# A change to a kernel

A Trainium2 kernel in Tile. Each change is traced through the code before it is run; then its result is given, and at the end why.

## The reference

~~~python
import numpy as np
import jax
import jax.numpy as jnp
def _softmax(x, axis=-1):
    return jax.nn.softmax(x, axis=axis)
def _gelu(x):
    return jax.nn.gelu(x, approximate=True)
def _silu(x):
    return jax.nn.silu(x)
def _sigmoid(x):
    return jax.nn.sigmoid(x)
def _layernorm(x, axis=-1, eps=1e-05):
    m = jnp.mean(x, axis=axis, keepdims=True)
    v = jnp.var(x, axis=axis, keepdims=True)
    return (x - m) / jnp.sqrt(v + eps)
def _scatter_add(tgt, idx, src, axis=0):
    return tgt.at[idx].add(src)
def _segment_sum(src, seg, n):
    return jax.ops.segment_sum(src, seg, n)
kernel_name = 'mk_adaln_d1_jaxref_r8_97f226'
def setup_inputs(seed: int=0):
    np.random.seed(seed)
    _w = jnp.asarray
    def _L0_attn_setup():
        import jax, jax.numpy as jnp
        import numpy as np
        LR = 0.001
        def _mlp(params, h):
            W1, b1, W2, b2 = params
            return jax.nn.silu(h @ W1 + b1) @ W2 + b2
        key = jax.random.key(seed)
        ks = jax.random.split(key, 6)
        B, S, D = (8, 256, 128)
        sc = 1.0 / np.sqrt(D)
        x = jax.random.normal(ks[0], (B, S, D), dtype=jnp.float32)
        W_Q = jax.random.normal(ks[1], (D, D), dtype=jnp.float32) * sc
        W_KV = jax.random.normal(ks[2], (D, 2 * D), dtype=jnp.float32) * sc
        W1 = jax.random.normal(ks[3], (D, D), dtype=jnp.float32) * sc
        b1 = jnp.zeros((D,), dtype=jnp.float32)
        W2 = jax.random.normal(ks[4], (D, D), dtype=jnp.float32) * sc
        b2 = jnp.zeros((D,), dtype=jnp.float32)
        return {'x': x, 'W_Q': W_Q, 'W_KV': W_KV, 'W1': W1, 'b1': b1, 'W2': W2, 'b2': b2}
    _L0_attn_in = _L0_attn_setup()
    def _L0_ffn_setup():
        import jax, jax.numpy as jnp
        import numpy as np
        import math
        D_MODEL, D_FF, N_EXPERTS, TOP_K, N_SHARED = (128, 512, 8, 2, 1)
        B, T = (4, 128)
        SCALE = 1.0 / math.sqrt(N_SHARED + TOP_K / N_EXPERTS)
        key = jax.random.key(seed)
        ks = jax.random.split(key, 10)
        s1 = 1.0 / math.sqrt(D_MODEL)
        s2 = 1.0 / math.sqrt(D_FF)
        return {'x': jax.random.normal(ks[0], (B, T, D_MODEL), dtype=jnp.float32), 'w_router': jax.random.normal(ks[1], (N_EXPERTS, D_MODEL), dtype=jnp.float32) * s1, 'W1': jax.random.normal(ks[2], (N_EXPERTS, D_FF, D_MODEL), dtype=jnp.float32) * s1, 'b1': jax.random.normal(ks[3], (N_EXPERTS, D_FF), dtype=jnp.float32) * 0.02, 'W2': jax.random.normal(ks[4], (N_EXPERTS, D_MODEL, D_FF), dtype=jnp.float32) * s2, 'b2': jax.random.normal(ks[5], (N_EXPERTS, D_MODEL), dtype=jnp.float32) * 0.02, 'Ws1': jax.random.normal(ks[6], (D_FF, D_MODEL), dtype=jnp.float32) * s1, 'bs1': jax.random.normal(ks[7], (D_FF,), dtype=jnp.float32) * 0.02, 'Ws2': jax.random.normal(ks[8], (D_MODEL, D_FF), dtype=jnp.float32) * s2, 'bs2': jax.random.normal(ks[9], (D_MODEL,), dtype=jnp.float32) * 0.02}
    _L0_ffn_in = _L0_ffn_setup()
    _L0_c = _w((lambda *s: np.random.randn(*s).astype(np.float32) * 0.05)(4, 128))
    _L0_wmod = _w((lambda *s: np.random.randn(*s).astype(np.float32) * 0.05)(128, 6 * 128) * 128 ** (-0.5))
    _d = {'L0_attn_x': _L0_attn_in['x'], 'L0_attn_W_Q': _L0_attn_in['W_Q'], 'L0_attn_W_KV': _L0_attn_in['W_KV'], 'L0_attn_W1': _L0_attn_in['W1'], 'L0_attn_b1': _L0_attn_in['b1'], 'L0_attn_W2': _L0_attn_in['W2'], 'L0_attn_b2': _L0_attn_in['b2'], 'L0_ffn_w_router': _L0_ffn_in['w_router'], 'L0_ffn_W1': _L0_ffn_in['W1'], 'L0_ffn_b1': _L0_ffn_in['b1'], 'L0_ffn_W2': _L0_ffn_in['W2'], 'L0_ffn_b2': _L0_ffn_in['b2'], 'L0_ffn_Ws1': _L0_ffn_in['Ws1'], 'L0_ffn_bs1': _L0_ffn_in['bs1'], 'L0_ffn_Ws2': _L0_ffn_in['Ws2'], 'L0_ffn_bs2': _L0_ffn_in['bs2'], 'L0_c': _L0_c, 'L0_wmod': _L0_wmod}
    _x0 = _d['L0_attn_x']
    _d['L0_attn_x'] = jax.random.normal(jax.random.fold_in(jax.random.key(seed), 1), (4, 1024, 128), dtype=_x0.dtype)
    del _x0
    return _d
def reference(L0_attn_x, L0_attn_W_Q, L0_attn_W_KV, L0_attn_W1, L0_attn_b1, L0_attn_W2, L0_attn_b2, L0_ffn_w_router, L0_ffn_W1, L0_ffn_b1, L0_ffn_W2, L0_ffn_b2, L0_ffn_Ws1, L0_ffn_bs1, L0_ffn_Ws2, L0_ffn_bs2, L0_c, L0_wmod):
    def _L0_attn_ref(x, W_Q, W_KV, W1, b1, W2, b2):
        import jax, jax.numpy as jnp
        import numpy as np
        LR = 0.001
        def _mlp(params, h):
            W1, b1, W2, b2 = params
            return jax.nn.silu(h @ W1 + b1) @ W2 + b2
        kv = x @ W_KV
        k, v = jnp.split(kv, 2, axis=-1)
        k = jnp.swapaxes(k, 0, 1)
        v = jnp.swapaxes(v, 0, 1)
        def loss_fn(params, k_t, v_t):
            return jnp.mean((_mlp(params, k_t) - v_t) ** 2)
        def step(params, kvt):
            k_t, v_t = kvt
            g = jax.grad(loss_fn)(params, k_t, v_t)
            new_params = tuple((p - LR * gp for p, gp in zip(params, g)))
            return (new_params, None)
        params, _ = jax.lax.scan(step, (W1, b1, W2, b2), (k, v))
        q = x @ W_Q
        return _mlp(params, q)
    def _L0_ffn_ref(x, w_router, W1, b1, W2, b2, Ws1, bs1, Ws2, bs2):
        import jax, jax.numpy as jnp
        import numpy as np
        import math
        D_MODEL, D_FF, N_EXPERTS, TOP_K, N_SHARED = (128, 512, 8, 2, 1)
        B, T = (4, 128)
        SCALE = 1.0 / math.sqrt(N_SHARED + TOP_K / N_EXPERTS)
        logits = jnp.einsum('btd,ed->bte', x, w_router)
        probs = jax.nn.softmax(logits, axis=-1)
        vals, idx = jax.lax.top_k(probs, TOP_K)
        gates = jnp.sum(jax.nn.one_hot(idx, N_EXPERTS, dtype=x.dtype) * vals[..., None], axis=-2)
        hs = jax.nn.gelu(jnp.einsum('btd,fd->btf', x, Ws1) + bs1)
        acc = jnp.einsum('btf,df->btd', hs, Ws2) + bs2
        h = jax.nn.gelu(jnp.einsum('btd,efd->btef', x, W1) + b1)
        y = jnp.einsum('btef,edf->bted', h, W2) + b2
        acc = acc + jnp.einsum('bted,bte->btd', y, gates)
        return SCALE * acc
    x = L0_attn_x
    mod = (_silu(L0_c) @ L0_wmod).reshape(L0_c.shape[0], 6, 1, -1)
    sa, ca, ga, sb, cb, gb = (mod[:, 0], mod[:, 1], mod[:, 2], mod[:, 3], mod[:, 4], mod[:, 5])
    ga = (2 * (ga >= 0) - 1) * jnp.maximum(jnp.abs(ga), 0.25)
    gb = (2 * (gb >= 0) - 1) * jnp.maximum(jnp.abs(gb), 0.25)
    h = _layernorm(x, axis=-1) * (1 + ca) + sa
    x = x + ga * _L0_attn_ref(h, L0_attn_W_Q, L0_attn_W_KV, L0_attn_W1, L0_attn_b1, L0_attn_W2, L0_attn_b2)
    h = _layernorm(x, axis=-1) * (1 + cb) + sb
    x = x + gb * _L0_ffn_ref(h, L0_ffn_w_router, L0_ffn_W1, L0_ffn_b1, L0_ffn_W2, L0_ffn_b2, L0_ffn_Ws1, L0_ffn_bs1, L0_ffn_Ws2, L0_ffn_bs2)
    return x
_drawn_inputs = setup_inputs
def setup_inputs(seed=0):
    import zlib
    import numpy as np
    out = dict(_drawn_inputs(seed))
    spreads = {'L0_attn_b1': (0.0, 0.558), 'L0_attn_b2': (0.0, 0.332)}
    factors = {'L0_attn_W_KV': 8.0,
     'L0_ffn_b1': 42.401,
     'L0_ffn_b2': 28.111,
     'L0_ffn_bs1': 8.0,
     'L0_ffn_bs2': 8.0}
    for name, (base, spread) in spreads.items():
        noise = np.random.default_rng([zlib.crc32(name.encode()), seed]).standard_normal(out[name].shape)
        drawn = base * np.exp(spread * noise) if base else spread * noise
        out[name] = jnp.asarray(drawn.astype(out[name].dtype))
    for name, factor in factors.items():
        out[name] = (out[name] * factor).astype(out[name].dtype)
    return out
~~~

## The kernel

This version passes the check below. Parts that the changes do not touch are left out, as marked.

~~~python
import math
from contextlib import ExitStack
import concourse.bass as bass
import concourse.tile as tile
from concourse import mybir
from concourse.bass import ts
from concourse.masks import make_identity
from concourse._compat import with_exitstack
F32 = mybir.dt.float32
AF = mybir.ActivationFunctionType
ALU = mybir.AluOpType
AX = mybir.AxisListType
PSUM = bass.MemoryType.PSUM
DRAM = bass.MemoryType.DRAM
P = 128
# ... lines 16 to 20 left out
def kernel_body(
# ... lines 22 to 26 left out
    w1: bass.AP,
    b1: bass.AP,
    w2: bass.AP,
    w2t: bass.AP,
    b2: bass.AP,
# ... lines 32 to 43 left out
):
    nc = tc.nc
    B, S, D = x.shape
    NE = e_b2.shape[0]
    NFC = e_w1t.shape[2] // P
    NX = NE + 1
    NCH = S // P
    NT = B * NCH
    BLK = 4
    NBLK = NT // BLK
    BT = BLK * P
    NTOK = NT * P
# ... lines 56 to 66 stand in the diff
    wpool = ctx.enter_context(tc.tile_pool(name="wpool", bufs=1))
    big = ctx.enter_context(tc.tile_pool(name="big", bufs=1))
    hpool = ctx.enter_context(tc.tile_pool(name="hpool", bufs=1))
    ct_sb = const.tile([P, B], F32, name="ct_sb")
    nc.sync.dma_start(ct_sb, c_t)
    wmod_sb = const.tile([P, 6, D], F32, name="wmod_sb")
# ... lines 73 to 76 left out
    def tok(ap, j):
        b, i = j // half, j % half
        return ap[b, i * BT:(i + 1) * BT, :].rearrange("(c p) d -> p c d", p=P)
    for j in order:
        nc.sync.dma_start(x_sb[:, ts(j, BLK), :], tok(x, j))
    wq_sb = const.tile([P, D], F32, name="wq_sb")
# ... lines 83 to 100 stand in the diff
    sw2 = const.tile([P, NFC, D], F32, name="sw2")
    eb1 = const.tile([P, NX, NFC], F32, name="eb1")
    eb2 = const.tile([P, D], F32, name="eb2")
    nc.vector.memset(eb2, 0.0)
    nc.gpsimd.dma_start(sw1, s_w1t)
    nc.gpsimd.dma_start(sw2, s_w2t)
# ... lines 107 to 110 left out
    ident = const.tile([P, P], F32, name="ident")
    make_identity(nc, ident)
    ones = const.tile([P, P], F32, name="ones")
    nc.vector.memset(ones, 1.0)
    halves = const.tile([P, 2], F32, name="halves")
    nc.vector.memset(halves[:, 0:1], 1.0)
    nc.vector.memset(halves[:, 1:2], 0.5)
    before = const.tile([P, WIN + ADV, B], F32, name="before")
    nc.gpsimd.memset(before, -ALPHA)
    nc.gpsimd.affine_select(
        out=before, in_=before, compare_op=ALU.is_gt, fill=0.0, base=0,
# ... lines 122 to 127 stand in the diff
    for e in range(NE):
        nc.vector.memset(desc[:, :, e:e + 1], float(NE - e))
    mod = const.tile([P, 6, B], F32, name="mod")
    gb_rep = const.tile([P, B, D], F32, name="gb_rep")
    sc_rep = const.tile([P, B, D], F32, name="sc_rep")
    sh_rep = const.tile([P, B, D], F32, name="sh_rep")
    with tc.tile_pool(name="mtmp", bufs=2) as mt, tc.tile_pool(
        name="mps", bufs=1, space=PSUM
    ) as mps:
        sc = mt.tile([P, B], F32, name="sc")
        nc.scalar.activation(sc, ct_sb, AF.Silu)
# ... lines 139 to 141 left out
        nc.vector.tensor_copy(mod, pm)
        for m in (1, 4):
            nc.vector.tensor_scalar_add(mod[:, m, :], mod[:, m, :], 1.0)
        for m in (2, 5):
            g = mod[:, m, :]
            sgn = mt.tile([P, B], F32, name="sgn")
            nc.vector.tensor_scalar(sgn, g, 0.0, 2.0, ALU.is_ge, ALU.mult)
            mag = mt.tile([P, B], F32, name="mag")
            nc.vector.tensor_scalar(mag, g, -1.0, None, ALU.mult)
            nc.vector.tensor_tensor(mag, mag, g, ALU.max)
            nc.vector.tensor_scalar(mag, mag, 0.25, SCALE if m == 5 else 1.0, ALU.max, ALU.mult)
            nc.vector.scalar_tensor_tensor(g, sgn, -1.0, mag, ALU.add, ALU.mult)
        for m, dst in ((5, gb_rep), (4, sc_rep), (3, sh_rep)):
            pg = mps.tile([P, B, D], F32, name="pg", bufs=2)
            for b in range(B):
                dg = mt.tile([P, P], F32, name="dg")
                nc.vector.tensor_scalar(dg, ident, mod[:, m, b:b + 1], None, ALU.mult)
                nc.tensor.matmul(pg[:, b, :], lhsT=ones, rhs=dg, start=True, stop=True)
            nc.vector.tensor_copy(dst, pg)
    mv = const.tile([P, NT, 2], F32, name="mv")
    rstd = const.tile([P, NT], F32, name="rstd")
# ... lines 163 to 167 left out
    def ln_rstd(j0, j1):
        r = rstd[:, j0 * BLK:j1 * BLK]
        nc.scalar.activation(r, mv[:, j0 * BLK:j1 * BLK, 1], AF.Sqrt, bias=eps_sb)
        nc.vector.reciprocal(r, r)
    def ln_apply(pool, psum, j, shift, scale, dst):
        b = j // half
        pt = psum.tile([P, BT], F32, name="pt", bufs=2)
        for i in range(BLK):
            c = j * BLK + i
            xh = pool.tile([P, D], F32, name="xh", bufs=4)
            nc.vector.tensor_scalar(
                xh, x_sb[:, c, :], mv[:, c, 0:1], rstd[:, c:c + 1], ALU.subtract, ALU.mult
            )
            nc.tensor.transpose(pt[:, ts(i, P)], xh, ident)
        nc.scalar.activation(
            dst, pt, AF.Identity, bias=mod[:, shift, b:b + 1], scale=mod[:, scale, b:b + 1]
        )
    hT = hpool.tile([P, NBLK, BT], F32, name="hT")
    with tc.tile_pool(name="scanbig", bufs=1) as sbig, tc.tile_pool(
        name="kdram", bufs=1, space=DRAM
    ) as kdp:
        kT = sbig.tile([P, S, B], F32, name="kT")
        vT = sbig.tile([P, S, B], F32, name="vT")
# ... lines 191 to 196 stand in the diff
            name="a_ps", bufs=2, space=PSUM
        ) as aps:
            for j in order:
                ln_stats(ap_, j)
                ln_rstd(j, j + 1)
            for j in order:
                b, s0 = j // half, (j % half) * BT
                ln_apply(ap_, aps, j, 0, 1, hT[:, j, :])
                for n in range(3):
                    pk = aps.tile([P, BT], F32, name="pk", bufs=3)
                    w = wq_sb if n == 2 else wkv_sb[:, ts(n, D)]
                    nc.tensor.matmul(pk, lhsT=w, rhs=hT[:, j, :], start=True, stop=True)
                    if n == 0:
                        nc.vector.tensor_copy(kT[:, s0:s0 + BT, b], pk)
                    elif n == 1:
                        nc.scalar.copy(vT[:, s0:s0 + BT, b], pk)
                    else:
                        nc.scalar.copy(qT[:, j, :], pk)
                pr = aps.tile([P, BLK, D], F32, name="pr", bufs=2)
                for i in range(BLK):
                    nc.tensor.matmul(
                        pr[:, i, :], lhsT=hT[:, j, ts(i, P)], rhs=wkv_sb[:, 0:D],
                        start=True, stop=True,
                    )
# ... lines 221 to 241 stand in the diff
            name="s_ps", bufs=1, space=PSUM
        ) as sps, tc.manual_schedule():
# ... lines 244 to 295 stand in the diff
                nc.gpsimd.tensor_tensor(ch[:, :, 0:n], cur, old, ALU.subtract)
                nc.gpsimd.tensor_tensor(
                    sq[:, 0, :, 0:n], ch[:, :, 0:n], ch[:, :, 0:n], ALU.mult
                )
                nc.gpsimd.tensor_tensor(sq[:, 1, :, 0:n], cur, cur, ALU.mult)
                for k in range(2):
# ... lines 302 to 435 stand in the diff
        ) as fps:
            worst = fp.tile([P, 4], F32, name="worst")
            nc.vector.tensor_reduce(
                worst, sums.rearrange("p k v q -> p (k v) q"), AX.X, ALU.max
            )
            pf = fps.tile([1, 4, P], F32, name="pf")
            for k in range(4):
                nc.tensor.transpose(pf[:, k, :], worst[:, k:k + 1], ident)
            top = fp.tile([1, 4], F32, name="top")
            nc.vector.tensor_reduce(top, pf, AX.X, ALU.max)
            ok = fp.tile([1, 2], F32, name="ok")
            nc.vector.scalar_tensor_tensor(
                ok, top[:, 2:4], TOL * TOL / NG, top[:, 0:2], ALU.mult, ALU.is_ge
            )
            nc.vector.tensor_tensor(ok[:, 0:1], ok[:, 0:1], ok[:, 1:2], ALU.mult)
# ... lines 451 to 457 stand in the diff
                with tc.For_i(0, S, 1) as t:
                    kt = op_.tile([P, B], F32, name="kt")
                    nc.vector.tensor_copy(kt, kT[:, bass.ds(t, 1), :].rearrange("p s b -> p (s b)"))
# ... lines 461 to 467 stand in the diff
                    nc.scalar.activation(t1, pz, AF.Tanh, bias=u[:, D + 1:D + 2], scale=0.5)
                    m1 = op_.tile([P, B], F32, name="m1")
                    nc.vector.scalar_tensor_tensor(m1, a1, 1.0, t1, ALU.subtract, ALU.mult)
# ... lines 471 to 480 stand in the diff
                        nc.tensor.transpose(pt1[:, k, :], src, ident)
                    r1 = op_.tile([B, 4, D + 1], F32, name="r1")
# ... lines 483 to 489 stand in the diff
                    nc.tensor.matmul(pu1[:, 0:D], lhsT=r1[:, 0, 0:D], rhs=z1, start=True, stop=True)
                    nc.tensor.matmul(
                        pu1[:, D:D + 2], lhsT=z1, rhs=halves[0:B, :], start=True, stop=True
                    )
                    pv1 = ops.tile([P, 2 * D + 1], F32, name="pv1")
                    nc.tensor.matmul(
                        pv1[:, 0:D], lhsT=r1[:, 1, 0:D], rhs=r1[:, 3, 0:D], start=True, stop=True
                    )
                    nc.tensor.matmul(
# ... lines 499 to 520 stand in the diff
                    nc.tensor.transpose(pyt[:, i, :], yg[:, ts(i, P)], ident)
                xs = x_sb[:, ts(j, BLK), :]
                nc.vector.tensor_tensor(xs, pyt, xs, ALU.add)
                ln_stats(bp, j)
    ln_rstd(0, NBLK)
# ... lines 526 to 538 left out
    with tc.tile_pool(name="r_sb", bufs=1) as rp, tc.tile_pool(
        name="r_ps", bufs=2, space=PSUM
    ) as rps:
        pl = rps.tile([P, NT, NE], F32, name="pl", bufs=1)
        for j in range(NBLK):
            b = j // half
            pt = rps.tile([P, BT], F32, name="pt")
            xh = rp.tile([P, BLK, D], F32, name="xh", bufs=2)
            for i in range(BLK):
                c = j * BLK + i
                nc.vector.tensor_scalar(
                    xh[:, i, :], x_sb[:, c, :], mv[:, c, 0:1], rstd[:, c:c + 1],
                    ALU.subtract, ALU.mult,
                )
                nc.tensor.transpose(pt[:, ts(i, P)], xh[:, i, :], ident)
            nc.scalar.activation(
                hT[:, j, :], pt, AF.Identity, bias=mod[:, 3, b:b + 1], scale=mod[:, 4, b:b + 1]
            )
            hr = rp.tile([P, BLK, D], F32, name="hr", bufs=2)
            nc.gpsimd.tensor_tensor(
                hr, xh, sc_rep[:, b:b + 1, :].to_broadcast([P, BLK, D]), ALU.mult
            )
            nc.gpsimd.tensor_tensor(
                hr, hr, sh_rep[:, b:b + 1, :].to_broadcast([P, BLK, D]), ALU.add
# ... lines 563 to 580 left out
        nc.vector.tensor_tensor(pr, pl, wide(mx), ALU.subtract)
        nc.scalar.activation(pr, pr, AF.Exp)
        sm = row("sm")
        nc.vector.tensor_reduce(sm, pr, AX.X, ALU.add)
        nc.vector.reciprocal(sm, sm)
        nc.vector.tensor_tensor(pr, pr, wide(sm), ALU.mult)
        left = pr
        for k in range(TOP_K):
            top = gate[:, k, :]
            nc.vector.tensor_reduce(top, left, AX.X, ALU.max)
            nc.vector.tensor_tensor(hit[k], left, wide(top), ALU.is_equal)
            nc.vector.tensor_tensor(hit[k], hit[k], desc.to_broadcast([P, NT, NE]), ALU.mult)
            nc.vector.tensor_reduce(mx, hit[k], AX.X, ALU.max)
            nc.vector.tensor_tensor(hit[k], hit[k], wide(mx), ALU.is_equal)
            if k + 1 < TOP_K:
                left = full("left")
                nc.vector.scalar_tensor_tensor(left, hit[k], -4.0, pr, ALU.mult, ALU.add)
        taken = full("taken")
        nc.vector.tensor_tensor(taken, hit[0], hit[1], ALU.add)
        nc.vector.tensor_tensor(gpad[:, :, 0:NE], pr, taken, ALU.mult)
    with tc.tile_pool(name="i_sb", bufs=1) as ip, tc.tile_pool(
        name="e_sb", bufs=2
    ) as ep, tc.tile_pool(name="e_ph", bufs=3, space=PSUM) as eph, tc.tile_pool(
        name="e_py", bufs=2, space=PSUM
    ) as epy, tc.tile_pool(name="e_pt", bufs=2, space=PSUM) as ept, tc.tile_pool(
        name="e_pi", bufs=1, space=PSUM
    ) as epi, tc.manual_schedule():
        def small(name, shape, dtype=F32):
            return ip.tile([P, *shape], dtype, name=name)
        ramp = small("ramp", [P], I32)
        nc.gpsimd.iota(ramp, pattern=[[1, P]], base=0, channel_multiplier=0)
# ... lines 612 to 614 left out
        nc.gpsimd.iota(
            row_i, pattern=[[1, TOP_K], [TOP_K * P, NT]], base=1, channel_multiplier=TOP_K
# ... lines 617 to 620 left out
        nc.gpsimd.iota(edge_i, pattern=[[P, NT]], base=0, channel_multiplier=0)
# ... lines 622 to 625 left out
        nc.gpsimd.affine_select(
            out=tri, in_=tri, compare_op=ALU.is_gt, fill=0.0, base=0, pattern=[[1, P]],
# ... lines 628 to 635 left out
        nc.vector.tensor_tensor(taken, hit[0], hit[1], ALU.add)
        nc.vector.tensor_copy(from_(cum[0], 0), taken)
        at, d = 0, 1
        while d < NT:
            nc.vector.tensor_tensor(
                from_(cum[1 - at], 0), from_(cum[at], 0), from_(cum[at], d), ALU.add
            )
            at, d = 1 - at, 2 * d
        inc = from_(cum[at], 0)
# ... lines 645 to 647 left out
        excl = from_(cum[1 - at], 0)
        nc.vector.tensor_tensor(excl, inc, taken, ALU.subtract)
# ... lines 650 to 660 left out
        nc.vector.tensor_reduce(tiles, over, AX.X, ALU.add)
        h0 = NE // 2
        nc.vector.tensor_copy(ends[0][:, h0:h0 + NE], tiles)
        at, d = 0, 1
        while d < NE:
            nc.vector.tensor_tensor(
                ends[1 - at][:, h0:h0 + NE], ends[at][:, h0:h0 + NE],
                ends[at][:, h0 - d:h0 - d + NE], ALU.add,
            )
            at, d = 1 - at, 2 * d
        end = ends[at][:, h0:h0 + NE]
        first_ = small("first", [NE])
        nc.vector.tensor_tensor(first_, end, tiles, ALU.subtract)
        off = small("off", [NE])
        nc.vector.scalar_tensor_tensor(
            off, first_, float(P), cnt[:, 0, :], ALU.mult, ALU.add
        )
        nc.vector.tensor_tensor(
            excl, excl, off.unsqueeze(1).to_broadcast([P, NT, NE]), ALU.add
        )
        place = small("place", [TOP_K, NT])
        for k in range(TOP_K):
            nc.vector.tensor_tensor(hit[k], hit[k], excl, ALU.mult)
            nc.vector.tensor_reduce(place[:, k, :], hit[k], AX.X, ALU.add)
# ... lines 685 to 691 left out
        nc.vector.scalar_tensor_tensor(loc, til, -float(P), place, ALU.mult, ALU.add)
# ... lines 693 to 698 left out
        nc.vector.tensor_reduce(whose, past, AX.X, ALU.add)
# ... lines 700 to 706 left out
        for k, g in groups:
            c = slice(g * GC, (g + 1) * GC)
# ... lines 709 to 719 left out
            for i, of in enumerate((row1, gate)):
                nc.vector.tensor_tensor(
                    val[:, :, i, :], eq, of[:, k, c].unsqueeze(2).to_broadcast([P, GC, NTL]),
                    ALU.mult,
# ... lines 724 to 733 left out
        def first(j):
            hs = ep.tile([P, NFC, BT], F32, name="hs")
            for f in range(NFC):
                ph = eph.tile([P, BT], F32, name="ph")
                nc.tensor.matmul(
                    ph, lhsT=sw1[:, ts(f, P)], rhs=hT[:, j, :], start=True, stop=True
                )
                nc.scalar.activation(
                    hs[:, f, :], ph, AF.Gelu_apprx_tanh, bias=eb1[:, NE, f:f + 1]
                )
            pgt = ept.tile([P, BT], F32, name="pgt", tag="pt")
            for i in range(BLK):
                nc.tensor.transpose(pgt[:, ts(i, P)], gpad[:, j * BLK + i, :], ident)
            gT = ep.tile([P, BT], F32, name="gT")
            nc.scalar.copy(gT, pgt)
            return hs, gT
        def second(j, hs, gT):
            py = epy.tile([P, BLK, D], F32, name="py")
            for i in range(BLK):
                nc.tensor.matmul(py[:, i, :], lhsT=gT[:, ts(i, P)], rhs=eb2, start=True, stop=False)
                for f in range(NFC):
                    nc.tensor.matmul(
                        py[:, i, :], lhsT=hs[:, f, ts(i, P)], rhs=sw2[:, f, :],
                        start=False, stop=(f == NFC - 1),
                    )
            nc.scalar.copy(acc[:, ts(j, BLK), :], py)
        n = 0
        pending = None
        for j in range(NBLK):
            out_ = first(j)
# ... lines 764 to 775 left out
        nc.vector.tensor_scalar(
            none, inv[:, 0, :], 0.0, float(4 * TOP_K * NTOK), ALU.is_equal, ALU.mult
        )
        rows_i = small("rows_i", [NTL], I32)
        nc.vector.scalar_tensor_tensor(
            rows_i, inv[:, 0, :], -1.0, none, ALU.add, ALU.add
# ... lines 782 to 788 left out
        for e in range(NE):
            dst = b1e if e else b1t
            nc.vector.scalar_tensor_tensor(
                dst, whose.unsqueeze(2).to_broadcast([P, NTL, NFC]), float(e),
                eb1[:, e:e + 1, :].to_broadcast([P, NTL, NFC]), ALU.is_equal, ALU.mult,
            )
            if e:
                nc.vector.tensor_tensor(b1t, b1t, b1e, ALU.add)
# ... lines 797 to 802 left out
        def weights(t):
# ... lines 804 to 806 left out
            w2t = ep.tile([P, NFC, D], F32, name="w2t", bufs=4)
            nc.sync.dma_start(
                w2t, e_w2t[:, bass.ds(e, 1), :, :].rearrange("p e c d -> p (e c) d")
            )
            return w1t, w2t
        def turn(t):
            pt = ept.tile([P, P], F32, name="pt2", tag="pt")
            nc.tensor.transpose(pt, xg_bufs[t % 6], ident)
            xT = ep.tile([P, P], F32, name="xT", bufs=3)
            nc.vector.tensor_copy(xT, pt)
            return xT
        def up(t, xT, w1t):
            ph = eph.tile([P, NFC, P], F32, name="ph2", tag="ph")
            hs = ep.tile([P, NFC, P], F32, name="hs2", bufs=3)
            for f in range(NFC):
                nc.tensor.matmul(
                    ph[:, f, :], lhsT=w1t[:, ts(f, P)], rhs=xT, start=True, stop=True
                )
            for f in range(NFC):
                nc.scalar.activation(
                    hs[:, f, :], ph[:, f, :], AF.Gelu_apprx_tanh, bias=b1t[:, t, f:f + 1]
                )
            return hs
        def down(t, hs, w2t):
            py = epy.tile([P, P], F32, name="py2", tag="py")
            for f in range(NFC):
                nc.tensor.matmul(
                    py, lhsT=hs[:, f, :], rhs=w2t[:, f, :], start=(f == 0), stop=(f == NFC - 1)
                )
            yg = ep.tile([P, P], F32, name="yg2", bufs=4)
            nc.vector.tensor_scalar(yg, py, gates[:, t:t + 1], None, ALU.mult)
            w = nc.gpsimd.indirect_dma_start(
# ... lines 839 to 841 left out
                in_=yg[:], in_offset=None, bounds_check=TOP_K * NTOK - 1, oob_is_err=False,
# ... lines 843 to 852 left out
        xT = turn(0)
        prev = None
        for t in range(NTL):
# ... lines 856 to 859 left out
            nxt = turn(t + 1) if t + 1 < NTL else None
            hs = up(t, xT, ws[t][0])
            if prev:
                down(*prev)
            prev = (t, hs, ws[t][1])
# ... lines 865 to 889 left out
def kernel(**inputs):
# ... lines 891 to 927 left out
    shape = inputs["L0_attn_x"].shape
# ... lines 929 to 933 left out
~~~

## The check

Each version is built for the chip and then run in the instruction-level simulator with its race detector on. The run must end, and the outputs must be finite and agree with the reference within bounds. A version can fail by a data race, a semaphore race, a deadlock, NaN or inf, wrong values, a read of memory that it has not written, or a refusal by the build. The simulator fills memory that was never written with NaN and refuses most reads of bytes that still belong to an earlier tile. Tile gives a tile its slot at its first write; tiles of one tag take their slots in the order in which the code first writes them, while other ready work may be reordered; a deadlock over slots is found when the kernel is built.

## Change 1, to the kernel above

~~~diff
--- before.py
+++ after.py
@@ -56,11 +56,14 @@
     NTL = TOP_K * NTOK // P + NE - 1
     WIN = 32
     ADV = 6
+    AHD = ADV
     NG = -(-S // ADV)
     R = WIN * B
     Q = ADV * B
+    C = R + AHD * B
+    NR = S * B
     GL = 32
-    TOL = 2.0 ** -16
+    TOL = 2.0 ** -15
     ALPHA = LR * 2.0 / (B * D)
     SCALE = 1.0 / math.sqrt(N_SHARED + TOP_K / NE)
     const = ctx.enter_context(tc.tile_pool(name="const", bufs=1))
@@ -83,18 +86,20 @@
     nc.scalar.dma_start(wq_sb, w_q)
     wkv_sb = const.tile([P, 2 * D], F32, name="wkv_sb")
     nc.scalar.dma_start(wkv_sb, w_kv)
+    a_bufs = [wpool.tile([P, D], F32, name=f"a{i}") for i in range(2)]
+    c_bufs = [wpool.tile([P, D], F32, name=f"c{i}") for i in range(2)]
     u_bufs = [wpool.tile([P, D + 2], F32, name=f"u{i}") for i in range(2)]
-    v_bufs = [wpool.tile([P, 2 * D + 1], F32, name=f"v{i}") for i in range(2)]
-    def load_params(u, v):
-        nc.scalar.dma_start(u[:, 0:D], w1)
+    v_bufs = [wpool.tile([P, D + 1], F32, name=f"v{i}") for i in range(2)]
+    def load_params(wa, wc, u, v):
+        nc.scalar.dma_start(wa, w1)
         nc.scalar.dma_start(u[:, D:D + 1], b1.rearrange("(p o) -> p o", o=1))
-        nc.scalar.dma_start(v[:, 0:D], w2)
-        nc.scalar.dma_start(v[:, D:2 * D], w2t)
-        nc.scalar.dma_start(v[:, 2 * D:2 * D + 1], b2.rearrange("(p o) -> p o", o=1))
+        nc.scalar.dma_start(wc, w2)
+        nc.scalar.dma_start(v[:, 0:D], w2t)
+        nc.scalar.dma_start(v[:, D:D + 1], b2.rearrange("(p o) -> p o", o=1))
         nc.vector.tensor_scalar(u[:, D + 1:D + 2], u[:, D:D + 1], 0.5, None, ALU.mult)
     def other(bufs, w):
         return bufs[0] if w is bufs[1] else bufs[1]
-    load_params(u_bufs[0], v_bufs[0])
+    load_params(a_bufs[0], c_bufs[0], u_bufs[0], v_bufs[0])
     wr_sb = const.tile([P, NE], F32, name="wr_sb")
     nc.gpsimd.dma_start(wr_sb, w_router_t)
     sw1 = const.tile([P, NFC * P], F32, name="sw1")
@@ -122,6 +127,8 @@
         pattern=[[B, WIN + ADV], [0, B]], channel_multiplier=-1,
     )
     before = before.rearrange("p s b -> p (s b)")
+    minus = const.tile([P, 1], F32, name="minus")
+    nc.vector.memset(minus, -ALPHA)
     eps_sb = const.tile([P, 1], F32, name="eps_sb")
     nc.vector.memset(eps_sb, EPS)
     desc = const.tile([P, 1, NE], F32, name="desc")
@@ -191,6 +198,7 @@
         qT = sbig.tile([P, NBLK, BT], F32, name="qT")
         k_dram = kdp.tile([S * B, D], F32, name="k_dram")
         k_tok = k_dram.rearrange("(s b) d -> b s d", b=B)
+        g_dram = kdp.tile([NR, NR], F32, name="g_dram")
         kc = kT.rearrange("p s b -> p (s b)")
         vc = vT.rearrange("p s b -> p (s b)")
         with tc.tile_pool(name="a_sb", bufs=2) as ap_, tc.tile_pool(
@@ -221,21 +229,48 @@
                 kr = ap_.tile([P, BLK, D], F32, name="kr")
                 nc.vector.tensor_copy(kr, pr)
                 nc.sync.dma_start(tok(k_tok, j), kr)
+            GW = C + P
+            gw_bufs = [ap_.tile([P, P + GW], F32, name=f"gw{i}", bufs=1) for i in range(3)]
+            for gw in gw_bufs:
+                nc.gpsimd.memset(gw[:, 0:P], 0.0)
+            for r in range(NR // P):
+                c0, c1 = r * P, min(r * P + GW, NR)
+                pg = aps.tile([P, GW], F32, name="pgk", tag="pk", bufs=3)
+                nc.tensor.matmul(
+                    pg[:, 0:c1 - c0], lhsT=kc[:, c0:c0 + P], rhs=kc[:, c0:c1],
+                    start=True, stop=True,
+                )
+                gw = gw_bufs[r % 3]
+                nc.vector.scalar_tensor_tensor(
+                    gw[:, P:2 * P], pg[:, 0:P], 1.0, before[:, 0:P], ALU.add, ALU.mult
+                )
+                if c1 > c0 + P:
+                    nc.scalar.activation(
+                        gw[:, 2 * P:P + c1 - c0], pg[:, P:c1 - c0], AF.Identity,
+                        bias=minus, scale=-ALPHA,
+                    )
+                z0 = P if r == 0 else 0
+                nc.sync.dma_start(
+                    g_dram[c0:c0 + P, c0 - P + z0:c1], gw[:, z0:P + c1 - c0]
+                )
         def span(i):
             return max(0, (i + 1) * ADV - WIN), min((i + 1) * ADV, S)
         NI = -(-(S + WIN) // ADV) - 1
         FIRST = ADV - WIN % ADV
         LG = 1 + (S - FIRST) // ADV
+        PF = 6
         assert (S - FIRST) % ADV == 0
         ad_bufs = [const.tile([P, D + 1], F32, name=f"ad{i}") for i in range(2)]
-        hm_bufs = [const.tile([P, R], F32, name=f"hm{i}") for i in range(2)]
-        k_rows = [sbig.tile([P, GL, D], F32, name=f"k_row{i}") for i in range(2)]
+        nm_bufs = [const.tile([P, C], F32, name=f"nm{i}") for i in range(2)]
+        k_rows = [sbig.tile([P, GL, D + 2], F32, name=f"k_row{i}") for i in range(2)]
         dl_bufs = [const.tile([P, D], F32, name=f"dl{i}") for i in range(2)]
         el_bufs = [const.tile([P, D], F32, name=f"el{i}") for i in range(2)]
         for i in range(2):
             nc.vector.memset(ad_bufs[i], 1.0)
-            for t in (hm_bufs[i], dl_bufs[i], el_bufs[i], k_rows[i]):
+            for t in (nm_bufs[i], dl_bufs[i], el_bufs[i], k_rows[i]):
                 nc.gpsimd.memset(t, 0.0)
+            nc.gpsimd.memset(k_rows[i][:, :, D:D + 1], 1.0)
+            nc.gpsimd.memset(k_rows[i][:, :, D + 1:D + 2], 0.5)
         sums = const.tile([P, 2, 2, Q], F32, name="sums")
         nc.gpsimd.memset(sums, 0.0)
         with tc.tile_pool(name="s_sb", bufs=2) as sp_, tc.tile_pool(
@@ -244,52 +279,60 @@
             def load_keys(c):
                 t, g0, g1 = k_rows[c % 2], c * GL, min((c + 1) * GL, LG)
                 if c == 0:
-                    nc.sync.dma_start(t[0:FIRST * B, 0, :], k_dram[0:FIRST * B, :])
+                    nc.sync.dma_start(t[0:FIRST * B, 0, 0:D], k_dram[0:FIRST * B, :])
                 lo = max(g0, 1)
                 r0 = (FIRST + (lo - 1) * ADV) * B
                 nc.sync.dma_start(
-                    t[0:Q, lo - g0:g1 - g0, :],
+                    t[0:Q, lo - g0:g1 - g0, 0:D],
                     k_dram[r0:r0 + (g1 - lo) * Q, :].rearrange("(g r) d -> r g d", r=Q),
                 )
             def leaving(first):
                 g = (first + ADV - FIRST) // ADV
                 return k_rows[g // GL % 2][:, g % GL, :]
-            def products(i):
+            def load_products(i):
                 (op, pe), (o, e) = span(i - 1), span(i)
-                ro, rn, q = (pe - op) * B, (e - o) * B, (o - op) * B
-                pg = sps.tile([P, R], F32, name="pg", tag="g", bufs=2)
+                el = min(e + AHD, S)
+                gm = sp_.tile([P, C], F32, name="gm", bufs=PF + 1)
+                nc.sync.dma_start(
+                    gm[0:(pe - op) * B, 0:(el - o) * B], g_dram[op * B:pe * B, o * B:el * B]
+                )
+                return gm
+            def base(i, wa, alone):
+                o, e = span(i)
+                n = (min(e + AHD, S) - o) * B
+                z = sps.tile([P, C], F32, name="z")
                 nc.tensor.matmul(
-                    pg[0:ro, 0:rn], lhsT=kc[:, op * B:pe * B], rhs=kc[:, o * B:e * B],
-                    start=True, stop=True,
-                )
-                def mask():
-                    gm = sp_.tile([P, R], F32, name="gm")
-                    nc.vector.scalar_tensor_tensor(
-                        gm[0:ro, 0:rn], pg[0:ro, 0:rn], 1.0, before[0:ro, q:q + rn],
-                        ALU.add, ALU.mult,
-                    )
-                    return gm
-                return mask
-            def base(i, u, alone):
+                    z[:, 0:n], lhsT=wa, rhs=kc[:, o * B:o * B + n], start=True, stop=alone
+                )
+                return z
+            def values(i, v):
                 o, e = span(i)
-                z = sps.tile([P, R], F32, name="z")
+                n = (min(e + AHD, S) - o) * B
+                vb = sp_.tile([P, C], F32, name="vb")
+                nc.gpsimd.tensor_scalar(
+                    vb[:, 0:n], vc[:, o * B:o * B + n], v[:, D:D + 1], None, ALU.subtract
+                )
+                return vb
+            def leave_u(first, dl):
+                pu = sps.tile([P, 2 * D + 2], F32, name="pu")
                 nc.tensor.matmul(
-                    z[:, 0:(e - o) * B], lhsT=u[:, 0:D], rhs=kc[:, o * B:e * B],
-                    start=True, stop=alone,
-                )
-                return z
-            def leave_u(first, dl):
-                pu = sps.tile([P, D + 2], F32, name="pu")
-                nc.tensor.matmul(
-                    pu[:, 0:D], lhsT=leaving(first), rhs=dl, start=True, stop=True
-                )
-                nc.tensor.matmul(pu[:, D:D + 2], lhsT=dl, rhs=halves, start=True, stop=True)
+                    pu[:, 0:D + 2], lhsT=dl, rhs=leaving(first), start=True, stop=True
+                )
                 return pu
             def leave_v(ad, el):
-                pv = sps.tile([P, 2 * D + 1], F32, name="pv")
-                nc.tensor.matmul(pv[:, 0:D], lhsT=ad[:, 0:D], rhs=el, start=True, stop=True)
-                nc.tensor.matmul(pv[:, D:2 * D + 1], lhsT=el, rhs=ad, start=True, stop=True)
+                pv = sps.tile([P, 2 * D + 2], F32, name="pv")
+                nc.tensor.matmul(pv[:, 0:D + 1], lhsT=el, rhs=ad, start=True, stop=True)
                 return pv
+            def update(bufs, w, p):
+                new, n = other(bufs, w), w.shape[1]
+                nc.vector.scalar_tensor_tensor(new, p[:, 0:n], -ALPHA, w, ALU.mult, ALU.add)
+                return new
+            def turn(p, w):
+                nc.tensor.transpose(p[:, D + 2:2 * D + 2], w[:, 0:D], ident)
+            def turned(bufs, w, p):
+                new = other(bufs, w)
+                nc.scalar.copy(new, p[:, D + 2:2 * D + 2])
+                return new
             def add_changes(cur, old, n):
                 sq = sp_.tile([P, 2, 2, Q], F32, name="sq")
                 ch = sp_.tile([P, 2, Q], F32, name="ch")
@@ -302,134 +345,126 @@
                     nc.gpsimd.tensor_tensor(
                         sums[:, k, :, 0:n], sums[:, k, :, 0:n], sq[:, k, :, 0:n], ALU.add
                     )
-            def update(bufs, w, p):
-                new = other(bufs, w)
-                nc.vector.scalar_tensor_tensor(new, p, -ALPHA, w, ALU.mult, ALU.add)
-                return new
             load_keys(0)
+            gms = {i: load_products(i) for i in range(1, PF + 1)}
             load_keys(1)
-            u, v = u_bufs[0], v_bufs[0]
-            z = base(0, u, True)
-            prev = gm = ph = pv = changes = None
+            wa, wc, u, v = a_bufs[0], c_bufs[0], u_bufs[0], v_bufs[0]
+            pt = sps.tile([P, 2 * D + 2], F32, name="pu")
+            turn(pt, wa)
+            nc.vector.tensor_copy(u[:, 0:D], pt[:, D + 2:2 * D + 2])
+            z = base(0, wa, True)
+            vb = values(0, v)
+            prev = pn = ph = None
             for i in range(NI):
                 o, e = span(i)
                 op, pe = span(i - 1) if i else (0, 0)
-                on = span(i + 1)[0] if i + 1 < NI else S
+                on, en = span(i + 1) if i + 1 < NI else (S, S)
                 ro, rn, q, qn = (pe - op) * B, (e - o) * B, (o - op) * B, (on - o) * B
-                cols = slice(q, q + rn)
+                rc, nx = (min(e + AHD, S) - o) * B, (en - on) * B
                 last = i + 1 == NI
+                y = sps.tile([P, C + P], F32, name="y")
                 da = sps.tile([P, D], F32, name="da")
                 if prev:
                     ae_p, ad_p, er_p, dz_p, q_p = prev
                     nc.tensor.matmul(
-                        z[:, 0:rn], lhsT=dz_p[0:ro, :], rhs=gm[0:ro, 0:rn],
+                        z[:, 0:rc], lhsT=dz_p[0:ro, :], rhs=gms.pop(i)[0:ro, 0:rc],
                         start=False, stop=True,
                     )
-                    hm, old = hm_bufs[i % 2], (pe - o) * B
+                    nm = nm_bufs[i % 2]
+                    nc.vector.scalar_tensor_tensor(
+                        nm[0:ro, 0:rn], pn[0:ro, 0:rn], 1.0, before[0:ro, q:q + rn],
+                        ALU.add, ALU.mult,
+                    )
+                    hm = sp_.tile([P, R], F32, name="hm")
                     nc.vector.tensor_tensor(
-                        hm[0:ro, 0:old], ph[0:ro, 0:old], before[0:ro, q:ro], ALU.mult
-                    )
-                if pv is not None:
-                    v = update(v_bufs, v, pv)
-                    pv = None
-                vb = sp_.tile([P, R], F32, name="vb")
-                nc.gpsimd.tensor_scalar(
-                    vb[:, 0:rn], vc[:, o * B:e * B], v[:, 2 * D:2 * D + 1], None, ALU.subtract
-                )
-                if changes:
-                    add_changes(*changes)
+                        hm[0:ro, 0:rn], ph[0:ro, 0:rn], before[0:ro, q:q + rn], ALU.mult
+                    )
+                    nc.tensor.matmul(
+                        y[:, 0:rc], lhsT=er_p[0:ro, :], rhs=nm[0:ro, 0:rc],
+                        start=True, stop=False,
+                    )
+                if i + PF < NI and i:
+                    gms[i + PF] = load_products(i + PF)
+                if q:
+                    pu = leave_u(op, dl)
+                    pv = leave_v(ad_p, el)
+                    u_new = update(u_bufs, u, pu)
+                ae = sp_.tile([P, 2, C], F32, name="ae", bufs=4)
+                at, et = ae[:, 0, :], ae[:, 1, :]
+                nc.scalar.activation(at[:, 0:rc], z[:, 0:rc], AF.Silu, bias=u[:, D:D + 1])
+                th = sp_.tile([P, R], F32, name="th")
+                nc.scalar.activation(
+                    th[:, 0:rn], z[:, 0:rn], AF.Tanh, bias=u[:, D + 1:D + 2], scale=0.5
+                )
+                mT = sp_.tile([P, R], F32, name="mT")
+                nc.vector.scalar_tensor_tensor(
+                    mT[:, 0:rn], at[:, 0:rn], 1.0, th[:, 0:rn], ALU.subtract, ALU.mult
+                )
+                nc.tensor.matmul(
+                    y[:, 0:rc], lhsT=wc, rhs=at[:, 0:rc], start=not prev, stop=True
+                )
+                tr = sps.tile([P, 2, P], F32, name="tr")
+                nc.tensor.transpose(tr[0:rn, 0, :], at[:, 0:rn], ident)
+                ad = ad_bufs[i % 2]
+                nc.scalar.copy(ad[0:rn, 0:D], tr[0:rn, 0, :])
                 if not last:
-                    mask = products(i + 1)
-                    gm = mask()
+                    pn = sps.tile([P, R], F32, name="pn", tag="g", bufs=2)
+                    nc.tensor.matmul(
+                        pn[0:rn, 0:nx], lhsT=at[:, 0:rn], rhs=at[:, qn:qn + nx],
+                        start=True, stop=True,
+                    )
                 if q:
-                    u_new = update(u_bufs, u, leave_u(op, dl))
+                    turn(pu, u_new)
+                    wa = turned(a_bufs, wa, pu)
                 if prev:
                     nc.tensor.matmul(
                         da[0:rn, :], lhsT=hm[0:ro, 0:rn], rhs=ad_p[0:ro, 0:D],
                         start=True, stop=False,
                     )
-                ae = ae_n if q else sp_.tile([P, 2, Q + R], F32, name="ae", bufs=4)
-                at, et = ae[:, 0, :], ae[:, 1, :]
-                nc.scalar.activation(at[:, cols], z[:, 0:rn], AF.Silu, bias=u[:, D:D + 1])
-                th = sp_.tile([P, R], F32, name="th")
-                nc.scalar.activation(
-                    th[:, 0:rn], z[:, 0:rn], AF.Tanh, bias=u[:, D + 1:D + 2], scale=0.5
-                )
-                y = sps.tile([P, 2 * P], F32, name="y")
-                if prev:
-                    pn = sps.tile([P, R], F32, name="pn", tag="g", bufs=2)
-                    nc.tensor.matmul(
-                        pn[0:ro, 0:rn], lhsT=at[:, 0:ro], rhs=at[:, cols], start=True, stop=True
-                    )
-                    nm = sp_.tile([P, R], F32, name="nm")
-                    nc.vector.scalar_tensor_tensor(
-                        nm[0:ro, 0:rn], pn[0:ro, 0:rn], 1.0, before[0:ro, cols],
-                        ALU.add, ALU.mult,
-                    )
-                nc.tensor.matmul(
-                    y[:, 0:rn], lhsT=v[:, 0:D], rhs=at[:, cols], start=True, stop=not prev
-                )
-                tr = sps.tile([P, 2, P], F32, name="tr")
-                nc.tensor.transpose(tr[0:rn, 0, :], at[:, cols], ident)
-                ad = ad_bufs[i % 2]
-                nc.scalar.copy(ad[0:rn, 0:D], tr[0:rn, 0, :])
-                mT = sp_.tile([P, R], F32, name="mT")
-                nc.vector.scalar_tensor_tensor(
-                    mT[:, 0:rn], at[:, cols], 1.0, th[:, 0:rn], ALU.subtract, ALU.mult
-                )
-                if prev:
-                    nc.tensor.matmul(
-                        y[:, 0:rn], lhsT=er_p[0:ro, :], rhs=nm[0:ro, 0:rn],
-                        start=False, stop=True,
-                    )
                 nc.tensor.transpose(tr[0:rn, 1, :], mT[:, 0:rn], ident)
-                if q:
-                    pv = leave_v(ad_p, el)
-                nc.vector.tensor_tensor(et[:, cols], y[:, 0:rn], vb[:, 0:rn], ALU.subtract)
+                nc.vector.tensor_tensor(et[:, 0:rc], y[:, 0:rc], vb[:, 0:rc], ALU.subtract)
+                v_new = update(v_bufs, v, pv) if q else v
                 dr = sp_.tile([P, D], F32, name="dr")
                 nc.vector.scalar_tensor_tensor(
                     dr[0:rn, :], ad[0:rn, 0:D], 1.0, tr[0:rn, 1, :], ALU.add, ALU.subtract
                 )
                 nc.tensor.matmul(
-                    da[0:rn, :], lhsT=et[:, cols], rhs=v[:, D:2 * D],
-                    start=not prev, stop=True,
-                )
-                nc.tensor.transpose(y[0:rn, P:2 * P], et[:, cols], ident)
+                    da[0:rn, :], lhsT=et[:, 0:rn], rhs=v[:, 0:D], start=not prev, stop=True
+                )
+                nc.tensor.transpose(y[0:rn, C:C + P], et[:, 0:rn], ident)
                 er = sp_.tile([P, D], F32, name="er")
-                nc.scalar.copy(er[0:rn, :], y[0:rn, P:2 * P])
+                nc.scalar.copy(er[0:rn, :], y[0:rn, C:C + P])
                 dz = sp_.tile([P, D], F32, name="dz")
                 nc.vector.scalar_tensor_tensor(
                     dz[0:rn, :], da[0:rn, :], 0.5, dr[0:rn, :], ALU.mult, ALU.mult
                 )
-                if q:
-                    u = u_new
                 if not last:
-                    left = (e - on) * B
                     ph = sps.tile([P, R], F32, name="ph", tag="g", bufs=2)
                     nc.tensor.matmul(
-                        ph[0:rn, 0:left], lhsT=et[:, cols], rhs=et[:, q + qn:q + rn],
+                        ph[0:rn, 0:nx], lhsT=et[:, 0:rn], rhs=et[:, qn:qn + nx],
                         start=True, stop=True,
                     )
-                    z = base(i + 1, u, False)
+                    z = base(i + 1, wa, False)
+                if q:
+                    turn(pv, v_new)
+                    wc = turned(c_bufs, wc, pv)
+                    u, v = u_new, v_new
+                if not last:
+                    vb = values(i + 1, v)
                 if qn:
                     dl, el = dl_bufs[i % 2], el_bufs[i % 2]
                     nc.gpsimd.tensor_copy(dl[0:qn, :], dz[0:qn, :])
                     nc.gpsimd.tensor_copy(el[0:qn, :], er[0:qn, :])
-                if not last and qn:
-                    ae_n = sp_.tile([P, 2, Q + R], F32, name="ae", bufs=4)
-                    nc.gpsimd.tensor_copy(ae_n[:, :, 0:qn], ae[:, :, q:q + qn])
-                changes = None
-                if prev and qn:
-                    changes = (ae[:, :, q:q + qn], ae_p[:, :, q_p + q:q_p + q + qn], qn)
+                    if prev:
+                        add_changes(ae[:, :, 0:qn], ae_p[:, :, q:q + qn], qn)
                 prev = (ae, ad, er, dz, q)
                 if i >= GL and i % GL == WIN // ADV + 1 and (i // GL + 1) * GL < LG:
                     load_keys(i // GL + 1)
-            if changes:
-                add_changes(*changes)
-            if pv is not None:
-                v = update(v_bufs, v, pv)
-            u = update(u_bufs, u, leave_u(o, dl))
-            v = update(v_bufs, v, leave_v(ad, el))
+            pu, pv = leave_u(o, dl), leave_v(ad, el)
+            u, v = update(u_bufs, u, pu), update(v_bufs, v, pv)
+            turn(pu, u)
+            turn(pv, v)
+            wa, wc = turned(a_bufs, wa, pu), turned(c_bufs, wc, pv)
         flag = const.tile([1, 1], mybir.dt.int32, name="flag")
         with tc.tile_pool(name="f_sb", bufs=1) as fp, tc.tile_pool(
             name="f_ps", bufs=1, space=PSUM
@@ -451,7 +486,7 @@
             nc.vector.tensor_scalar(flag, ok[:, 0:1], -1.0, 1.0, ALU.mult, ALU.add)
         again = nc.values_load(flag[0:1, 0:1], min_val=0, max_val=1)
         with tc.If(again > 0):
-            load_params(u, v)
+            load_params(wa, wc, u, v)
             with tc.tile_pool(name="o_sb", bufs=1) as op_, tc.tile_pool(
                 name="o_ps", bufs=1, space=PSUM
             ) as ops:
@@ -461,7 +496,7 @@
                     vt = op_.tile([P, B], F32, name="vt")
                     nc.vector.tensor_copy(vt, vT[:, bass.ds(t, 1), :].rearrange("p s b -> p (s b)"))
                     pz = ops.tile([P, B], F32, name="pz1")
-                    nc.tensor.matmul(pz, lhsT=u[:, 0:D], rhs=kt, start=True, stop=True)
+                    nc.tensor.matmul(pz, lhsT=wa, rhs=kt, start=True, stop=True)
                     a1 = op_.tile([P, B], F32, name="a1")
                     nc.scalar.activation(a1, pz, AF.Silu, bias=u[:, D:D + 1])
                     t1 = op_.tile([P, B], F32, name="t1")
@@ -471,10 +506,10 @@
                     d1 = op_.tile([P, B], F32, name="d1")
                     nc.vector.scalar_tensor_tensor(d1, a1, 1.0, m1, ALU.add, ALU.subtract)
                     py = ops.tile([P, B], F32, name="py1")
-                    nc.tensor.matmul(py, lhsT=v[:, 0:D], rhs=a1, start=True, stop=True)
+                    nc.tensor.matmul(py, lhsT=wc, rhs=a1, start=True, stop=True)
                     e1 = op_.tile([P, B], F32, name="e1")
                     nc.vector.scalar_tensor_tensor(
-                        e1, py, v[:, 2 * D:2 * D + 1], vt, ALU.add, ALU.subtract
+                        e1, py, v[:, D:D + 1], vt, ALU.add, ALU.subtract
                     )
                     pt1 = ops.tile([B, 4, D], F32, name="pt1")
                     for k, src in enumerate((kt, a1, d1, e1)):
@@ -483,7 +518,7 @@
                     nc.vector.memset(r1, 1.0)
                     nc.vector.tensor_copy(r1[:, :, 0:D], pt1)
                     pd = ops.tile([B, D], F32, name="pd")
-                    nc.tensor.matmul(pd, lhsT=e1, rhs=v[:, D:2 * D], start=True, stop=True)
+                    nc.tensor.matmul(pd, lhsT=e1, rhs=v[:, 0:D], start=True, stop=True)
                     z1 = op_.tile([B, D], F32, name="z1")
                     nc.vector.scalar_tensor_tensor(z1, pd, 0.5, r1[:, 2, 0:D], ALU.mult, ALU.mult)
                     pu1 = ops.tile([P, D + 2], F32, name="pu1")
@@ -499,22 +534,25 @@
                         pv1[:, D:2 * D + 1], lhsT=r1[:, 3, 0:D], rhs=r1[:, 1, :],
                         start=True, stop=True,
                     )
-                    nc.vector.scalar_tensor_tensor(u, pu1, -ALPHA, u, ALU.mult, ALU.add)
-                    nc.vector.scalar_tensor_tensor(v, pv1, -ALPHA, v, ALU.mult, ALU.add)
+                    for w, p in (
+                        (wa, pu1[:, 0:D]), (u[:, D:D + 2], pu1[:, D:D + 2]),
+                        (wc, pv1[:, 0:D]), (v, pv1[:, D:2 * D + 1]),
+                    ):
+                        nc.vector.scalar_tensor_tensor(w, p, -ALPHA, w, ALU.mult, ALU.add)
         with tc.tile_pool(name="b_sb", bufs=2) as bp, tc.tile_pool(
             name="b_ps", bufs=2, space=PSUM
         ) as bps:
             for j in range(NBLK):
                 b = j // half
                 pz = bps.tile([P, BT], F32, name="pz")
-                nc.tensor.matmul(pz, lhsT=u[:, 0:D], rhs=qT[:, j, :], start=True, stop=True)
+                nc.tensor.matmul(pz, lhsT=wa, rhs=qT[:, j, :], start=True, stop=True)
                 aq = bp.tile([P, BT], F32, name="aq")
                 nc.scalar.activation(aq, pz, AF.Silu, bias=u[:, D:D + 1])
                 py = bps.tile([P, BT], F32, name="py")
-                nc.tensor.matmul(py, lhsT=v[:, 0:D], rhs=aq, start=True, stop=True)
+                nc.tensor.matmul(py, lhsT=wc, rhs=aq, start=True, stop=True)
                 yg = bp.tile([P, BT], F32, name="yg")
                 nc.vector.tensor_scalar(
-                    yg, py, v[:, 2 * D:2 * D + 1], mod[:, 2, b:b + 1], ALU.add, ALU.mult
+                    yg, py, v[:, D:D + 1], mod[:, 2, b:b + 1], ALU.add, ALU.mult
                 )
                 pyt = bps.tile([P, BLK, D], F32, name="pyt")
                 for i in range(BLK):
~~~

### Trace

1. Inventory, in the order of the diff.
- Constants: `AHD`=6, `C`=128+24=152, `NR`=4096; `TOL` is doubled.
- Parameters: new `a_bufs`, `c_bufs`; `v_bufs` narrows to 129 columns; `load_params` takes four tiles.
- `minus`: [P,1] constant.
- `g_dram`: DRAM tile [4096, 4096].
- Pool a_sb: three `gw` tiles of 128+280=408 columns; PSUM `pgk` on tag `pk`; one store per 128-row block.
- Scan constants: `nm_bufs` of 152 columns; `k_rows` gains two columns (1.0 and 0.5).
- Scan helpers: `load_products` reads `g_dram` into `gm` (7 slots); `base`, `values`, `leave_u`, `leave_v`, `turn` and `turned` change.
- Scan body: lookahead columns `rc` beside `rn`; `pn` is issued one trip earlier.
- Fallback loop and final MLP: new parameter names.

2. PSUM in the scan. Tags are z, pu, pv, y, da and tr with one bank each, and g with two, so 8 banks. Widths are y 280, pu and pv 258, z 152 fp32, all below 512. In a_ps, pt 2 + pk 3 + pr 2 = 7 banks, and `pgk` at 280×4=1120 bytes fits one. Space holds.

3. Spans. `span(i)` gives (0,6), (0,12), ..., i=4 (0,30), i=5 (4,36), then o=6i-26. `NI`=ceil(1056/6)-1=175, and the last trip, i=174, has o=1018, e=1024, rn=24, qn=24. `FIRST`=4 and `LG`=171, and the assert 1020%6==0 holds.

4. Are all columns of `nm[0:ro, 0:rc]` written, given that only `0:rn` is written per trip? `nm_bufs` are memset to 0. While rn grows, the columns above rn are still zero. In steady state rn=128 and columns 128:152 stay zero. At the tail e=1020 gives rn=128, rc=144; once e=1024, rc=rn. No stale column enters.

5. Does `pn`'s right side stay inside what `at` holds? qn+nx=(en-o)·4, and rc=(min(e+6,S)-o)·4, with en=min(e+6,S). They are equal, so `at[:, qn:qn+nx]` ends exactly at rc. In steady state that is columns 24:152. The same holds for `et` in `ph`.

6. Parameter tiles. `turn(pt, wa)` followed by the copy rewrites `u[:, 0:D]` as W1 transposed, before any `update` reads it. `leave_u` now gives dl.T @ [keys, 1, 0.5], which is the transposed gradient with the two bias columns, matching u. `leave_v` gives el.T @ [ad, 1], matching `w2t` and b2. Rows of `dl` and `el` above qn are zeros from the memset; the first departure writes 16 rows and later ones 24. `turn` transposes back, and `turned` copies the result out. `update` reads `p[:, 0:n]` with n=130 or 129, inside 258.

7. Accumulation groups. `y[:, 0:rc]` starts with `er_p` and closes with `wc`, or with `wc` alone on trip 0 (`start=not prev`). The transpose into `y[0:rn, C:C+P]` comes after the stop. z starts in `base` and closes with the `gms` matmul; no other write enters its bank between. da has its own bank. `turn(pu, ...)` clears bits in a bank whose group is finished, and clearing leaves data alone, as the Trainium skill's PSUM page states.

8. Writes to `g_dram`. Block r stores rows c0..c0+127. The columns come from `c0 - P + z0:c1` with `c1 = min(r * P + GW, NR)`, and GW=280.
- r=0: z0=128, columns 0:280, source `gw[:, 128:408]`.
- r=1: columns 0:408, source `gw[:, 0:408]`.
- r=31: c0=3968, c1=4096, columns 3840:4096, source 256 wide.
Shapes agree, and the `gw` bytes stored are written by the memset, the masked block and the ACTIVATE. For each row the written columns are therefore c0-128 to c0+279.

9. Reads of `g_dram`: rows `op * B:pe * B`, columns `o * B:el * B`.
- i=1: op=0, pe=6, o=0, el=18. Rows 0:24, columns 0:72, written.
- i=6: op=4, pe=36, o=10, e=42, el=48. Rows 16:144, columns 40:192. Rows 16:128 have 0:280, rows 128:144 have 0:408. Written.
- Low side in general: the last row is op·4+127, so its c0-128 is at most op·4-1, below the first column op·4+24. It closes.
- High side: in steady state the last column end is op·4+24+152=op·4+176, while the first row lies in a block starting at c0, written to c0+280. That asks for op·4-c0 ≤ 104.

10. Can op·4 modulo 128 exceed 104? The values of op are 4, 10, 16, 22, 28, so op·4 is 16, 40, 64, 88, 112. The fifth is 112. For i=10, `span(9)`=(28,60), `span(10)`=(34,66), el=72. The read is rows 112:240, columns 136:288. Rows 112:128 belong to block 0, whose only store ends at column 280. Columns 280:288 of those sixteen rows are written by nobody: block 1 stores rows 128:256 only, and there is no fill of `g_dram`. Later offsets of 112 and 120 repeat this.

11. Are those bytes consumed? `load_products(10)` is issued in trip i=4 (`i + PF < NI and i`). In trip 10, rc=152 and `gms.pop(i)[0:ro, 0:rc]` takes all columns; the hole is rows 0:16, columns 144:152. No mask is applied after the load. z columns 144:152 become NaN, then `at`, `y` and `et`, and `pn` and `ph` read columns 24:152. A NaN would reach `nm`, `hm` and the weights, with nothing to drop it.

12. Remaining places. `load_keys` writes `0:D` only, preserving the 1.0 and 0.5 columns. `minus` is written before its use. GpSimd touches only SBUF in `values`. In the fallback, `v[:, D:D + 1]` and `pv1[:, D:2 * D + 1]` are both consistent with the 129-column v. The g tag has two slots: pn(i) and ph(i) are read early in trip i+1, before pn(i+1). Tile tracks the store-to-load order on `g_dram`, which is a pool tile. No build refusal or unordered access appears. How far the six-token lookahead, computed without its own `nm` term, moves the values cannot be settled by counting.

13. Weighing. The hole in `g_dram` is independent of schedule and data. Its first appearance is the load for i=10, before any resulting NaN in z. The forecast is a read of never-written DRAM, with NaN as the form it would take if the load itself were let through.

Verdict before the run: it reads memory that it has not written, or goes out of bounds (chance of passing: 5 in 100).

### Result

The version produced NaN or inf.

~~~text
NonfiniteError: g_dram_229 has 128 nan elements, 0.6578947368421052%
~~~

## Trying a fix

Steps 10 and 11 found this hole in g_dram. The load for i=10 reads a 128 by 152 block, and 128 / (128 * 152) is 0.6578947% of it: rows 112:128, columns 280:288, 16 by 8 elements beyond GW=280. The later offset 120 needs 120+176=296 columns from c0.

~~~diff
--- before.py
+++ after.py
@@ -230,5 +230,5 @@
                 nc.vector.tensor_copy(kr, pr)
                 nc.sync.dma_start(tok(k_tok, j), kr)
-            GW = C + P
+            GW = C + P + Q
             gw_bufs = [ap_.tile([P, P + GW], F32, name=f"gw{i}", bufs=1) for i in range(3)]
             for gw in gw_bufs:
~~~

GW becomes 304, above the largest need of 296, as op*4 is always a multiple of 8 and its remainder modulo 128 is at most 120. The product takes 1216 bytes, inside one bank; each gw grows by 96 bytes per partition. The edge is still clipped at NR, and c0-128 on the low side is unchanged. The risk left is numerical: the lookahead columns lack their nm term. Trip-by-trip windows, matrix turns and PSUM groups agree with the old recurrence. Chance of passing: 85 in 100.

The patched version passed the check.

The run confirms that the wider band closes the hole; the patched version was not run on a chip. This cures the fault: the missing products are now computed and stored, with no order added and no part of the change given up. No other printed place needs the same mend. The forecast's agreement "with the old recurrence" is too wide: the old `pn` multiplied the activations of the trip that used it, while the new one multiplies those of the trip before, the lookahead columns among them. The pass does not show whether `tc.If(again > 0)` was taken, so it does not show that the windowed scan alone meets the bounds.

## Why change 1 failed

The deciding rule, that DRAM never written reads as NaN in F32, is the simulator's; the hole itself comes from the code. Before the change, `products(i)` computed each trip's block from `kc` for exactly the rows and columns that the trip used, so no stored band could fall short.

The code settles the chip as well (not run): nothing masks `gm`, so leftover HBM bytes would enter z columns 144:152, then `at`, `pn` and the next trip's `nm`. How wrong the result becomes depends on those bytes and on whether the flag sends the kernel into the fallback loop.

The trace in hindsight. Step 10 decided it, on steps 8 and 9, and step 11 carried the hole to its consumer.

Two statements are too wide. Step 8 says "For each row the written columns are therefore c0-128 to c0+279". Block 0 has 0:280, and the last blocks stop at 4096, as the same step's own cases show; the finding is unaffected. Step 11 says that a NaN would reach the weights "with nothing to drop it". The fallback, if the flag selects it, reloads the weights through `load_params`; whether a NaN would set the flag is not shown.

Step 13 allowed for NaN as the form of the unwritten read, and that is how it was reported. Step 12's doubt over the six-token lookahead is settled only for the outputs of this check: the patched version keeps the lookahead and passes, but the result does not show whether the fallback ran.

To carry over. When on-the-fly products are replaced by a banded matrix stored in 128-row blocks, compare the last column read by the first row of a window with the end of that row's block, for the largest offset of the window within a block. Here steps of 24 rows reach offset 120, which the first few trips do not show.
